# A change to a kernel

A Trainium2 kernel in raw Bass. Each change is traced through the code before it is run; then its result is given, and at the end why.

## The inputs

From the reference program:

~~~python
kernel_name = 'mk_dlrm_tower_d1_rec_r8_42eb0e'
~~~

The reference program's inputs, by name, type and shape:

~~~text
dense_ctx: float32 [512, 16]
ids: int32 [512, 39]
tbl_0: float32 [125000, 16]
tbl_1: float32 [12500, 16]
tbl_2: float32 [1250, 16]
tbl_3: float32 [1000, 16]
tbl_4: float32 [1250, 16]
tbl_5: float32 [1000, 16]
tbl_6: float32 [125000, 16]
tbl_7: float32 [1250, 16]
tbl_8: float32 [1250, 16]
tbl_9: float32 [125000, 16]
tbl_10: float32 [125000, 16]
tbl_11: float32 [12500, 16]
tbl_12: float32 [1250, 16]
tbl_13: float32 [125000, 16]
tbl_14: float32 [1000, 16]
tbl_15: float32 [125000, 16]
tbl_16: float32 [1250, 16]
tbl_17: float32 [1000, 16]
tbl_18: float32 [1250, 16]
tbl_19: float32 [1250, 16]
tbl_20: float32 [1000, 16]
tbl_21: float32 [1250, 16]
tbl_22: float32 [1000, 16]
tbl_23: float32 [125000, 16]
tbl_24: float32 [125000, 16]
tbl_25: float32 [1250, 16]
tbl_26: float32 [1250, 16]
tbl_27: float32 [125000, 16]
tbl_28: float32 [1000, 16]
tbl_29: float32 [125000, 16]
tbl_30: float32 [1250, 16]
tbl_31: float32 [1000, 16]
tbl_32: float32 [1250, 16]
tbl_33: float32 [1000, 16]
tbl_34: float32 [1250, 16]
tbl_35: float32 [125000, 16]
tbl_36: float32 [125000, 16]
tbl_37: float32 [1250, 16]
tbl_38: float32 [1250, 16]
W_top1: float32 [272, 512]
b_top1: float32 [512]
W_top2: float32 [512, 256]
b_top2: float32 [256]
W_top3: float32 [256, 1]
L0_rec_W0: float32 [1, 1521, 128]
L0_rec_W1: float32 [1, 4992, 128]
~~~

## The kernel

This version passes the check below. Parts that the changes do not touch are left out, as marked.

~~~python
from contextlib import ExitStack
import concourse.bass as bass
from concourse import mybir
F32 = mybir.dt.float32
BF16 = mybir.dt.bfloat16
F16 = mybir.dt.float16
F32R = mybir.dt.float32r
I32 = mybir.dt.int32
U8 = mybir.dt.uint8
ACT = mybir.ActivationFunctionType
ALU = mybir.AluOpType
B, M, D = 512, 39, 16
H = 128
CH = 128
NCH = B // CH
BB = 32
NB = CH // BB
GB = 8
NG = BB // GB
COLS = BB * D
P3 = 3 * M
PAIRS = M * (M + 1) // 2
NT = -(-PAIRS // 128)
FULL = NT - 1
LEFT = PAIRS - 128 * FULL
ROWS = [128] * FULL + [96]
DVE_ROUNDS = (1, 3, 5)
ACT_TO = [n - sum(m < n for m in DVE_ROUNDS) for n in range(NT + 1)]
DVE_TO = [n - ACT_TO[n] for n in range(NT + 1)]
LAG = 2
LAG1 = 4
CUTS = (0, 32, 39)
SEAMS = (1,)
SPLIT_AT = (4, 6)
TURNS = ((0, 5), (5, 11), (11, 16))
G_AT = 4
G_KEPT = 2
XT_AT = 3
SPREAD_AT = 4
MO = M + 1
QB = GB // 2
QC = MO * QB
HALF = D * QB
XBUFS = 3
K = NCH * NB
TILES = NT * K
RING = 4
RING2 = 8
HOT = 5
LATER = 4
DENSE, F1, F2 = 16, 512, 256
M1, M2 = F1 // 128, F2 // 128
SP = 125
VOCAB = [125000, 12500, 1250, 1000, 1250, 1000, 125000, 1250, 1250, 125000, 125000, 12500, 1250, 125000, 1000, 125000,
         1250, 1000, 1250, 1250, 1000, 1250, 1000, 125000, 125000, 1250, 1250, 125000, 1000, 125000, 1250, 1000, 1250,
         1000, 1250, 125000, 125000, 1250, 1250]
ORDER = [f for v in (1250, 1000) for f in range(M) if VOCAB[f] == v] + [f for f in range(M) if VOCAB[f] > 1250]
SETS = [(0, 8, 10), (8, 8, 10), (16, 9, 8)]
PAIRS_OF = [rows // 2 for _, _, rows in SETS]
E = 3 * 16
NS = 25
PARTS = (0, 3, 2, 2)
LATE_AT = (NT + 1, NT + 3)
LOOK_AT = 4
SLOTS = LATER * sum(PARTS)
HEAD_SLOTS = 16
PIECES = ((0, 16), (16, NS), (NS, M))
ACT_FIELDS = 5
def build_tower(nc, ids, tables, pair_w_a, pair_w_b, touches, select, w1, w_top1, w_dense, w_top2, b_top2, w_top3,
                dense_t, ident_b, ident_f, own_row, ident_h, row_ids, small_tables, y):
    with ExitStack() as ctx:
        def sb(name, shape, dt=F32):
            return ctx.enter_context(nc.sbuf_tensor(name, shape, dt))
        def bank(name):
            return ctx.enter_context(nc.psum_tensor(name, [128, 512], F32))
        def sem(name):
            return ctx.enter_context(nc.semaphore(name))
        ids_sb = sb("ids_sb", [128, NCH * M], I32)
        pair_w_hi = sb("pair_w_hi", [128, NT, H], F32R)
        pair_w_lo = sb("pair_w_lo", [128, FULL, H], F32R)
        sel = sb("sel", [P3, NT, 128], BF16)
        odd = sb("odd", [128, NCH, NS], I32)
        later_ids = sb("later_ids", [SP, SLOTS, CH], F16)
        row_id = sb("row_id", [SP, len(SETS), max(PAIRS_OF)])
        tab_parts0 = sb("tab_parts0", [SP, 8, 10, 3, D], BF16)
        tab_parts1 = sb("tab_parts1", [SP, 8, 10, 3, D], BF16)
        half_h = sb("half_h", [128, NCH, NS], F16)
        eye_h = sb("eye_h", [128, 128], F16)
        later_hot = sb("later_hot", [SP, HOT, LATER, CH], BF16)
        later_low = sb("later_low", [128, LATER * max(PARTS) * D], I32)
        wt1 = sb("wt1", [128, 2, F1])
        wtd = sb("wtd", [128, F1])
        wt2 = sb("wt2", [128, M1, F2])
        bt2 = sb("bt2", [128, M2])
        wt3 = sb("wt3", [128, M2])
        dense_sb = sb("dense_sb", [128, B])
        dense_h1 = sb("dense_h1", [128, M1, B - CH])
        idb = sb("idb", [128, 128], BF16)
        idf = sb("idf", [128, 128])
        emb = sb("emb", [128, NCH * M * D])
        rest = sb("rest", [128, M * D])
        later_looked = rest[:, 0:LATER * max(PARTS) * E].rearrange("b (f q d) -> b f q d", q=3, d=D)
        parts = sb("parts", [128, D, 3, M], BF16)
        x3 = sb("x3", [P3, 2, NB * NG * 2, D, QB], BF16)
        own = sb("own", [128, QB])
        xblk = sb("xblk", [128, XBUFS, NG, QB, MO])
        with ExitStack() as early:
            def sb_early(name, shape, dt=F32):
                return early.enter_context(nc.sbuf_tensor(name, shape, dt))
            wa = sb_early("wa", [128, NT, H])
            wb = sb_early("wb", [128, NT, H])
            touch = sb_early("touch", [128, NT, M])
            half_i = sb_early("half_i", [128, NCH, NS], I32)
            looked = sb_early("looked", [128, NS, 3, D])
            low_word = sb_early("low_word", [128, NS * D], I32)
            tab = [sb_early(f"tab{n}", [SP, w, rows, D]) for n, (_, w, rows) in enumerate(SETS)]
            tab_parts = [tab_parts0, tab_parts1, sb_early("tab_parts2", [SP, *SETS[2][1:], 3, D], BF16)]
            onehot = [sb_early(f"onehot{n}", [SP, PAIRS_OF[n], SETS[n][1], CH], BF16) for n in range(len(SETS))]
            pair_w = sb_early("pair_w", [128, NT, H])
        prod = sb("prod", [128, RING, COLS])
# ... lines 121 to 134 left out
        misc_bank = bank("misc_bank")
# ... lines 136 to 168 left out
        h1_sum = sem("h1_sum")
        gathered = [[sem(f"gathered{c}_{p}") for p in range(len(SPLIT_AT) if c else 1)] for c in range(NCH)]
        split_first_done = sem("split_first_done")
        split_left = sem("split_left")
# ... lines 173 to 187 left out
        xt_done = sem("xt_done")
        xblk_ones = sem("xblk_ones")
        xblk_done = sem("xblk_done")
        l1_done = sem("l1_done")
        later_spread = sem("later_spread")
        later_ids_ok = sem("later_ids_ok")
        later_hot_done = sem("later_hot_done")
        later_row = sem("later_row")
        x1_kept = sem("x1_kept")
        x1_turned = sem("x1_turned")
        x1_done = sem("x1_done")
        g_mm = sem("g_mm")
        g_act = sem("g_act")
        g_dve = sem("g_dve")
        z2_mm = sem("z2_mm")
        z2_done = sem("z2_done")
# ... lines 204 to 209 left out
        y_out = sem("y_out")
        def wait(eng, s, value):
            if value > 0:
                eng.wait_ge(s, value)
        def upper(ap):
            return ap.bitcast(BF16).rearrange("p (n two) -> p n two", two=2)[:, :, 1]
        def by_d(ap):
            return ap.rearrange("p (i d) -> p d i", d=D)
        def low_bytes(ap):
            return ap.rearrange("p f r d -> p (f r d)").bitcast(U8).rearrange(
                "p (n d four) -> p n four d", d=D, four=4)[:, :, 0:2, :]
        def pieces(c):
            return len(PIECES) + c * len(SPLIT_AT)
        def wait_whole(eng, c, f1):
            if c == 0 or PARTS[c]:
                eng.wait_ge(words_done, lookups(c) if c or f1 == M else sum(f + w <= f1 for f, w, _ in SETS))
            if c:
                for p in range(len(SPLIT_AT)):
                    if CUTS[p + 1] <= f1:
                        eng.wait_ge(gathered[c][p], 16 * (CUTS[p + 1] - max(CUTS[p], first_gathered(c))))
            elif f1 == M:
                eng.wait_ge(gathered[0][0], gathers(0))
        def piece(c, f1):
            return pieces(c - 1) + CUTS.index(f1) if c else [end for _, end in PIECES].index(f1) + 1
        def piece_of(c, f):
            return [f < end for end in CUTS[1:]].index(True) if c else 0
        def rows_before(n):
            return sum(PAIRS_OF[:n])
        def halved(bank):
            return bank[0:SP, :].bitcast(F16)
        def bank_fields(n):
            w = SETS[n][1]
            m = -(-w // 2)
            return (look_bank[n][0], 0, m), (look_bank[n][1], m, w - m)
        def looked_rows(bank, fields, row):
            return bank[:, 0:fields * 2 * E].rearrange("b (f r e) -> b f r e", r=2, e=E)[:, :, row, :]
        def nth(c, part):
            return sum(PARTS[:c]) + part
        def picks(c, part):
            return len(SETS) + nth(c, part) + 1
        def first_gathered(c):
            return LATER * PARTS[c] if c else NS
        def look_step(c, part):
            return ((c - 1) * NB + part + (c > 1)) * NT + LOOK_AT
        def look_at(n):
            return [(c, part) for c in range(1, NCH) for part in range(PARTS[c]) if look_step(c, part) == n]
        def looks_ahead_of(n):
            return sum(look_step(c, part) < n for c in range(1, NCH) for part in range(PARTS[c]))
        def hot_at(n):
            return [(c, part, r) for c in range(1, NCH) for part in range(PARTS[c]) for r in range(HOT)
                    if max(look_step(c, part) - 6 + r, 0) == n]
        def later_cols(f):
            return g_bank[f // 2][:, f % 2 * 2 * E:(f % 2 + 1) * 2 * E]
        def later_rows(half, row):
            return looked_rows(g_bank[half], 2, row)
        def turned_x1(k):
            return x1_banks[0 if k == K - 1 else k % 2]
        def lookups(c):
            return len(SETS) + sum(parts > 0 for parts in PARTS[:c + 1])
        def gathers(c):
            return 16 * (M - first_gathered(c))
        def turn_banks(c):
            return (x1_banks[0], misc_bank, pair_bank[0]) if c else (turn_bank, misc_bank, pair_bank[0])
        def turned_x(c, part):
            d0, d1 = TURNS[part]
            return (x3[:, c % 2, :, d0:d1, :].rearrange("p g d b -> p d g b"),
                    turn_banks(c)[part][0:P3, 0:(d1 - d0) * CH // 2].bitcast(BF16).rearrange(
                        "p (d g b) -> p d g b", g=NB * NG * 2, b=QB))
        def ended(k):
            return (k + 1) % NB == 0 and (k + 1) // NB in SEAMS
        def block_rows(k):
            return x3[:, k // NB % 2, k % NB * NG * 2:(k % NB + 1) * NG * 2, :, :].rearrange("p g d b -> p (g d b)")
        def hi(n):
            return prod_hi[0:ROWS[n % NT], n % RING2, :]
        def lo(n):
            return prod_lo[:, n % RING2, :] if n % NT < FULL else prod_hi[32:64, n % RING2, :]
        def g_cols(k, pair, half):
            b0 = (k % NB) * BB + pair * 2 * GB
            return g_sb[:, k // NB % 2, :, b0:b0 + 2 * GB].rearrange("p i (g h b) -> p i g h b", g=2, b=QB)[:, :, :, half, :]
        def g_out(k, pair, half):
            if k == K - 1 and pair == 1:
                return (turned_x1(k) if half else misc_bank)[:, 0:2 * QC]
            if pair == 1 and not ended(k):
                return x1_banks[k % 2][:, 0:2 * QC] if half else misc_bank[:, QC:3 * QC]
            return g_bank[half][:, 0:2 * QC]
        def g_bank_cols(k, pair, half):
            return g_out(k, pair, half).rearrange("p (g b i) -> p i g b", g=2, b=QB)
        def x1_halves(k):
            return (slice(0, COLS // 2), slice(COLS // 2, COLS)) if k == K - 1 else (slice(0, COLS),)
        block = ctx.enter_context(nc.Block())
        @block.sync
        def _(sp):
# ... lines 302 to 305 left out
            for n, (f0, w, rows) in enumerate(SETS):
                for at in (slice(0, 112), slice(112, SP)):
                    sp.dma_start(tab[n][at, :, :, :], small_tables[n][at]).then_inc(tab_in[n], 16)
            sp.dma_start(idb[:, :], ident_b).then_inc(small_in, 16)
# ... lines 310 to 335 left out
        def _(pool):
            pool.wait_ge(ids_in, 16)
            for c in range(NCH):
                for f in range(first_gathered(c), M):
                    at = (c * M + f) * D
                    pool.indirect_dma_start(
                        out=emb[:, at:at + D], out_offset=None, in_=tables[f],
                        in_offset=bass.IndirectOffsetOnAxis(ap=ids_sb[:, c * M + f:c * M + f + 1], axis=0),
                    ).then_inc(gathered[c][piece_of(c, f)], 16)
        @block.tensor
        def _(pe):
            def turn(c, part):
                pe.wait_ge(split_first_done, pieces(c))
                pe.wait_ge(split_mid, pieces(c))
                pe.wait_ge(split_done, pieces(c))
                kept = 2 * (c * NB - (1 if c in SEAMS else 2))
                if c and part == 0:
                    pe.wait_ge(g_dve, kept)
                if c and part == 1:
                    pe.wait_ge(g_act, kept)
                d0, d1 = TURNS[part]
                out = turn_banks(c)[part][0:P3, :].bitcast(BF16).rearrange("p (d b) -> p d b", b=CH)
# ... lines 358 to 360 left out
            def select_pair(n):
                k, t = divmod(n, NT)
                if n % (NT * NB) == 0:
                    pe.wait_ge(x3_a, 2 * (k // NB + 1))
                    pe.wait_ge(x3_b, k // NB + 1)
                wait(pe, sq_done, n - 1)
                pe.matmul(pair_bank[n % 2][0:ROWS[t], :], sel[:, t, 0:ROWS[t]], block_rows(k),
                          start=True, stop=True).then_inc(pair_sel, 1)
            def turn_x(k):
                wait(pe, xblk_done, k)
                pe.wait_ge(x3_b, k // NB + 1)
                wait(pe, g_act, 2 * (k - 1))
                for g in range(NG):
                    mm = pe.matmul(misc_bank[:, g * MO:g * MO + M], block_rows(k)[:, g * H:(g + 1) * H],
                                   sel[:, 0, 0:M], start=True, stop=True)
                mm.then_inc(xt_done, 1)
            def layer1(n):
                k, t = divmod(n, NT)
                pe.wait_ge(lo_done, n + 1)
                if t == 0:
                    wait(pe, x1_done, k - 1)
                    wait(pe, g_dve, 2 * (k - 1))
                    if k == 1:
                        pe.wait_ge(dense_act, 2)
                p = slice(0, ROWS[t])
                mm = pe.matmul(x1_banks[k % 2][:, :], pair_w_hi[p, t, :], hi(n), start=(t == 0), stop=(t == FULL))
                if t < FULL:
                    pe.matmul(x1_banks[k % 2][:, :], pair_w_hi[p, t, :], lo(n), start=False, stop=False)
                    mm = pe.matmul(x1_banks[k % 2][:, :], pair_w_lo[p, t, :], hi(n), start=False, stop=False)
                mm.then_inc(l1_done, 1)
            def turn_x1(k):
                pe.wait_ge(x1_kept, k + 1)
                if k == K - 1:
                    pe.wait_ge(g_dve, 2 * k)
                for g in range(NG):
                    if k == K - 1 and g == NG // 2:
                        pe.wait_ge(x1_kept, K + 1)
                    mm = pe.transpose(turned_x1(k)[:, g * H:(g + 1) * H], x1h[:, g * 128:(g + 1) * 128], idf[:, :])
                mm.then_inc(x1_turned, 1)
            def contract_d(k, pair):
                if k == 0 and pair == 0:
                    pe.wait_ge(dense_dve, 2)
                if pair == 0:
                    pe.wait_ge(x1_done, k + 1)
                    pe.wait_ge(xblk_done, k + 1 if ended(k) else min(k + 2, K))
                    pe.wait_ge(picked, len(SETS) + looks_ahead_of((k + 2) * NT))
                    wait(pe, g_act, 2 * k)
                    wait(pe, g_dve, 2 * k)
                elif k == K - 1:
                    pe.wait_ge(x1_done, K + 1)
                elif ended(k):
                    pe.wait_ge(g_act, 2 * k + 1)
                    pe.wait_ge(g_dve, 2 * k + 1)
                for at in range(2):
                    g = 2 * pair + at
                    for half in range(2):
                        rows = slice(half * HALF, (half + 1) * HALF)
                        mm = pe.matmul(g_out(k, pair, half)[:, at * QC:(at + 1) * QC], x1_t[rows, g * H:(g + 1) * H],
                                       xblk[rows, k % XBUFS, g, :, :].rearrange("p b i -> p (b i)"), start=True, stop=True)
                mm.then_inc(g_mm, 1)
            def look_up_later(c, part):
                pe.wait_ge(picked, len(SETS) + nth(c, part))
                pe.wait_ge(dense_dve, 2)
                wait(pe, g_act, 2 * (look_step(c, part) // NT - 1))
                wait(pe, g_dve, 2 * (look_step(c, part) // NT - 1))
                for r in range(HOT):
                    pe.wait_ge(later_hot_done, HOT * nth(c, part) + r + 1)
                    for f in range(LATER):
                        rows = tab_parts[part // 2][:, LATER * (part % 2) + f, 2 * r:2 * r + 2, :, :]
                        mm = pe.matmul(later_cols(f), later_hot[:, r, f, :],
                                       rows.rearrange("p r q d -> p (r q d)"), start=(r == 0 and f % 2 == 0),
                                       stop=(r == HOT - 1 and f % 2 == 1))
                    mm.then_inc(later_row, 1)
            def spread_later(q, bank):
                for s in range(8 * q, min(8 * q + 8, SLOTS)):
                    c = [s < LATER * sum(PARTS[:n + 1]) for n in range(NCH)].index(True)
                    f = s - LATER * sum(PARTS[:c])
                    mm = pe.transpose(halved(bank)[:, s % 8 * CH:(s % 8 + 1) * CH],
                                      half_h[:, c, f:f + 1].to_broadcast([128, SP]), eye_h[:, :])
                mm.then_inc(later_spread, 1)
            def layer2(c, i0, i1):
                if i0 == 0:
                    pe.wait_ge(g_act, 2 * NB * (c + 1))
                    pe.wait_ge(g_dve, 2 * NB * (c + 1))
                    wait(pe, y_kept, c)
                for i in range(i0, i1):
                    mm = pe.matmul(turn_bank[:, 0:CH], w1_sb[:, i, :], g_sb[:, c % 2, i, :], start=(i == 0), stop=(i == M - 1))
                if i1 == M:
                    mm.then_inc(z2_mm, 1)
            def columns(banks, m):
                return banks[m][:, m * CH:(m + 1) * CH]
            def h1_part(c, m, part, last=False):
                cols = slice(m * 128, (m + 1) * 128)
                w, rows = ((wtd[:, cols], dense_sb[:, c * CH:(c + 1) * CH]), (wt1[:, 0, cols], g_sb[:, c % 2, M, :]),
                           (wt1[:, 1, cols], z2[:, :]))[part]
                return pe.matmul(columns(h1_banks[last], m), w, rows, start=(part == (not last)), stop=(part == 2))
            def dense_part(m):
                pe.matmul(dense_bank[m][:, 0:B - CH], wtd[:, m * 128:(m + 1) * 128], dense_sb[:, 0:B - CH], start=True,
                          stop=True).then_inc(dense_mm, 1)
            def mlp1(c):
                pe.wait_ge(z2_done, c + 1)
                for m in range(M1):
                    for part in (1, 2):
                        mm = h1_part(c, m, part)
                    mm.then_inc(h1_mm, 1)
            def last_mlp1():
                for m in range(M1):
                    h1_part(NCH - 1, m, 1, True)
                pe.wait_ge(z2_done, NCH)
                for m in range(M1):
                    h1_part(NCH - 1, m, 2, True).then_inc(h1_mm, 1)
            def mlp2(c, last=False):
                if not last:
                    pe.wait_ge(h1_done, M1 * (c + 1))
                for m in range(M2):
                    for q in range(M1):
                        if last and m == 0:
                            pe.wait_ge(h1_done, M1 * c + q + 1)
                        mm = pe.matmul(columns(h2_banks[last], m), wt2[:, q, m * 128:(m + 1) * 128], h1[:, q, :],
                                       start=(q == 0), stop=(q == M1 - 1))
                    mm.then_inc(h2_mm, 1)
            def mlp3(c, last=False):
                if not last:
                    pe.wait_ge(h2_done, M2 * (c + 1))
                for q in range(M2):
                    if last:
                        pe.wait_ge(h2_done, M2 * c + q + 1)
                    mm = pe.matmul(y_bank[last][0:1, 0:CH], wt3[:, q:q + 1], h2[:, q, :], start=(q == 0),
                                   stop=(q == M2 - 1))
                mm.then_inc(y_mm, 1)
            def seam(c):
                n, k = c * NB * NT, c * NB
                for m in range(n - LAG1, n):
                    layer1(m)
                    if m % NT == G_AT:
                        contract_d(k - 2, 0)
                        contract_d(k - 2, 1)
                turn_x1(k - 1)
                contract_d(k - 1, 0)
                turn(c, 0)
                pe.wait_ge(xblk_done, k)
                turn(c, 1)
                pe.wait_ge(sq_done, n - 1)
                turn(c, 2)
                contract_d(k - 1, 1)
                select_pair(n)
                select_pair(n + 1)
                turn_x(k)
                layer2(c - 1, 0, 4)
                select_pair(n + 2)
                layer2(c - 1, 4, 8)
                select_pair(n + 3)
                layer2(c - 1, 8, 13)
            def step(n):
                c, j, t = n // (NT * NB), n // NT % NB, n % NT
                m = n - LAG1
                k, u = divmod(m, NT)
                if c in SEAMS and j == 0 and t < LAG1:
                    if t == 0:
                        seam(c)
                    return
                late = 1 <= c < NCH and j == 0
                if late and t == 0:
                    layer1(m)
                    layer1(m + 1)
                    pe.wait_ge(x1_done, n // NT - 1)
                    turn(c, 0)
                    pe.wait_ge(xblk_done, n // NT)
                    turn(c, 1)
                    pe.wait_ge(sq_done, n - 1)
                    turn(c, 2)
                    layer1(m + 2)
                if n < TILES:
                    select_pair(n)
                if m >= 0 and (not late or t >= LAG1):
                    layer1(m)
                if late and t == 1:
                    layer1(m + 2)
                if t == XT_AT and n < TILES:
                    turn_x(n // NT)
                if u == 0 and k >= 1 and not ended(k - 1):
                    turn_x1(k - 1)
                if u == G_AT and k >= 1 and not ended(k - 1):
                    contract_d(k - 1, 0)
                    contract_d(k - 1, 1)
                if n >= TILES:
                    return
                if n in LATE_AT:
                    pe.wait_ge(dense_act, 2)
                    pe.wait_ge(later_ids_ok, HEAD_SLOTS // 8 + LATE_AT.index(n))
                    spread_later(HEAD_SLOTS // 8 + LATE_AT.index(n), turn_bank)
                for part in look_at(n):
                    look_up_later(*part)
                if c in SEAMS and 13 + 3 * (NT * j + t - LAG1) < M:
                    layer2(c - 1, 13 + 3 * (NT * j + t - LAG1), min(16 + 3 * (NT * j + t - LAG1), M))
                if j == 2 and c >= 1 and c not in SEAMS:
                    layer2(c - 1, 3 * t, 3 * t + 3)
                if j == 3 and c >= 1 and t < 6 and c not in SEAMS:
                    layer2(c - 1, 21 + 3 * t, 24 + 3 * t)
                if j == 0 and c >= 2 and t == 2:
                    mlp1(c - 2)
                if j == 0 and c >= 2 and t == 6:
                    mlp2(c - 2)
                if j == 1 and c >= 2 and t == 3:
                    mlp3(c - 2)
            pe.wait_ge(eye_in, 16)
            pe.wait_ge(half_ok, 1)
            for f in range(NS):
                mm = pe.transpose(halved(id_bank[f // 8])[:, f % 8 * CH:(f % 8 + 1) * CH],
                                  half_h[:, 0, f:f + 1].to_broadcast([128, SP]), eye_h[:, :])
                if f % 8 == 7 or f == NS - 1:
                    mm.then_inc(id_spread, 1)
                if f == 7:
                    for q in range(HEAD_SLOTS // 8):
                        spread_later(q, later_id_bank[q])
            for n in range(len(SETS)):
                pe.wait_ge(tab_hi, n + 1)
                pe.wait_ge(tab_low, n + 1)
                if n == 1:
                    pe.wait_ge(later_ids_ok, 1)
                if n == 2:
                    pe.wait_ge(tab_low_rest, 1)
                    pe.wait_ge(onehot_done, rows_before(3))
                for r in range(PAIRS_OF[n]):
# ... lines 585 to 591 left out
                mm.then_inc(looked_up, 1)
            pe.wait_ge(later_ids_ok, HEAD_SLOTS // 8)
            pe.wait_ge(pair_w_in, 48)
            for w_pair in (wa, wb):
# ... lines 596 to 614 left out
            pe.wait_ge(idf_in, 16)
            for n in range(LAG1, NB * NT):
                step(n)
            pe.wait_ge(w1_in, 16)
            pe.wait_ge(mlp_in, 16 * 4)
            for n in range(NB * NT, TILES):
                step(n)
            step(TILES)
# ... lines 623 to 631 left out
            for m in range(M1):
                if m == M1 - 1:
                    pe.wait_ge(g_act, 2 * K)
                h1_part(NCH - 1, m, 0, True)
            layer2(NCH - 1, 0, M)
# ... lines 637 to 640 left out
        def _(dve):
            def split_rest(c, f0=0, f1=M):
                fields = slice(f0 * D, f1 * D)
                wait_whole(dve, c, f1)
                wait(dve, split_mid, pieces(c - 1) if c else 0)
                x = emb[:, c * M * D + f0 * D:c * M * D + f1 * D]
                dve.tensor_tensor(rest[:, fields], x, upper(x), ALU.subtract).then_inc(split_left, 1)
            def split_lo(c, f0=0, f1=M):
                fields = slice(f0 * D, f1 * D)
                dve.wait_ge(split_left, piece(c, f1))
                wait(dve, turned, len(TURNS) * c)
                dve.tensor_tensor(parts[:, :, 2, f0:f1], by_d(rest[:, fields]), by_d(upper(rest[:, fields])),
                                  ALU.subtract).then_inc(split_done, 1)
            def halve_ids():
                dve.wait_ge(ids_in, 16)
                small = ids_sb[:, :].rearrange("b (c f) -> b c f", c=NCH)[:, :, 0:NS]
                dve.tensor_scalar(half_i[:, :, :], small, 1, None, ALU.logical_shift_right).then_inc(ids_halved, 1)
                dve.wait_ge(ids_halved, 1)
                dve.tensor_copy(half_h[:, :, :], half_i[:, :, :]).then_inc(half_ok, 1)
                dve.tensor_scalar(odd[:, :, :], small, 1, None, ALU.bitwise_and).then_inc(odd_ok, 1)
            def one_hot(n):
                w = SETS[n][1]
                dve.wait_ge(id_spread, n + 1 if w == 8 else n + 2)
                for r in range(PAIRS_OF[n]):
                    for f0 in range(0, w, 8):
                        f1 = min(f0 + 8, w)
                        last = dve.tensor_scalar(onehot[n][:, r, f0:f1, :].rearrange("p w b -> p (w b)"),
                                                 halved(id_bank[n + f0 // 8])[:, 0:(f1 - f0) * CH], row_id[:, n, r:r + 1],
                                                 None, ALU.is_equal)
                    last.then_inc(onehot_done, 1)
            def keep_low_rest():
                dve.wait_ge(tab_in[2], 32)
                dve.tensor_copy(tab_parts[2][:, ACT_FIELDS:, :, 1:3, :].rearrange("p f r q d -> p (f r) q d"),
                                low_bytes(tab[2][:, ACT_FIELDS:, :, :])).then_inc(tab_low_rest, 1)
            def pick(n):
                dve.wait_ge(odd_ok, 1)
                dve.wait_ge(looked_ok, n + 1)
                for bank, first, fields in bank_fields(n):
                    f0 = SETS[n][0] + first
                    last = dve.copy_predicated(looked[:, f0:f0 + fields, :, :].rearrange("b f q d -> b f (q d)"),
                                               odd[:, 0, f0:f0 + fields].unsqueeze(2).to_broadcast([128, fields, E]),
                                               looked_rows(bank, fields, 1))
                last.then_inc(picked, 1)
            def pick_later(c, part):
                dve.wait_ge(looked_ok, picks(c, part))
                for half in range(2):
                    f0 = LATER * part + 2 * half
                    last = dve.copy_predicated(later_looked[:, f0:f0 + 2, :, :].rearrange("b f q d -> b f (q d)"),
                                               odd[:, c, f0:f0 + 2].unsqueeze(2).to_broadcast([128, 2, E]),
                                               later_rows(half, 1))
                last.then_inc(picked, 1)
            def words(n, c=0):
                f0, w = (0, LATER * PARTS[c]) if c else SETS[n][:2]
                done = lookups(c) if c else n + 1
                dve.wait_ge(picked, picks(c, PARTS[c] - 1) if c else n + 1)
                low, words_in = (later_low[:, 0:w * D], later_looked[:, 0:w, :, :]) if c else (
                    low_word[:, f0 * D:(f0 + w) * D], looked[:, f0:f0 + w, :, :])
                dve.scalar_tensor_tensor(low.rearrange("b (f d) -> b f d", d=D), words_in[:, :, 2, :], 256.0,
                                         words_in[:, :, 1, :], ALU.mult, ALU.add).then_inc(low_ok, 1)
                dve.wait_ge(low_ok, done)
                at = (c * M + f0) * D
                dve.tensor_tensor(emb[:, at:at + w * D].bitcast(I32).rearrange("b (f d) -> b f d", d=D),
                                  words_in[:, :, 0, :].bitcast(I32), low.rearrange("b (f d) -> b f d", d=D),
                                  ALU.bitwise_or).then_inc(words_done, 1)
            def keep_turned(c):
                for part in (0, 2):
                    dve.wait_ge(turned, len(TURNS) * c + part + 1)
                    dve.tensor_copy(*turned_x(c, part)).then_inc(x3_a, 1)
            def later_one_hot(c, part, r):
                at = HOT * nth(c, part) + r
                s = LATER * nth(c, part)
                dve.wait_ge(later_ids_ok, s // 8 + 1)
                wait(dve, later_row, at + 1 - HOT)
                dve.tensor_scalar(later_hot[:, r, :, :].rearrange("p w b -> p (w b)"),
                                  later_ids[:, s:s + LATER, :].rearrange("p w b -> p (w b)"),
                                  row_id[:, 0, r:r + 1], None, ALU.is_equal).then_inc(later_hot_done, 1)
            def round_hi(n):
                k, t = divmod(n, NT)
                dve.wait_ge(sq_done, n + 1)
                wait(dve, l1_done, n + 1 - RING2)
                dve.tensor_copy(hi(n), prod[0:ROWS[t], n % RING, :]).then_inc(hi_dve, 1)
            def take_lo(n):
                k, t = divmod(n, NT)
                if t in DVE_ROUNDS:
                    dve.wait_ge(hi_dve, len(DVE_ROUNDS) * k + DVE_TO[t + 1])
                else:
                    dve.wait_ge(hi_act, (NT - len(DVE_ROUNDS)) * k + ACT_TO[t + 1])
                wait(dve, l1_done, n + 1 - RING2)
                rows = slice(0, 128) if t < FULL else slice(32, 64)
                dve.tensor_tensor(lo(n), prod[rows, n % RING, :], prod_hi[rows, n % RING2, :],
                                  ALU.subtract).then_inc(lo_done, 1)
            def tile(n):
                if n < TILES + 1 and (n - 1) % NT in DVE_ROUNDS:
                    round_hi(n - 1)
                if LAG <= n < TILES + LAG and not (n % (NT * NB) == 0 and NT * NB <= n < TILES or n % (NT * NB) == 1 and NT * NB <= n < TILES):
                    take_lo(n - LAG)
            def spread_x(k):
                dve.wait_ge(xt_done, k + 1)
                wait(dve, g_mm, 2 * (k - XBUFS + 1))
                x_turned = misc_bank[:, 0:NG * MO].rearrange("p (g i) -> p g i", g=NG)[:, :, 0:M]
                dve.tensor_tensor(xblk[:, k % XBUFS, :, :, 0:M], x_turned.unsqueeze(2).to_broadcast([128, NG, QB, M]),
                                  own[:, :].unsqueeze(1).unsqueeze(3).to_broadcast([128, NG, QB, M]),
                                  ALU.mult).then_inc(xblk_done, 1)
            def keep_g(k, pair):
                dve.wait_ge(g_mm, 2 * k + pair + 1)
                dve.tensor_copy(g_cols(k, pair, 1), g_bank_cols(k, pair, 1)).then_inc(g_dve, 1)
            def relu1(c, last=False):
                if last:
                    for m in range(M1):
                        dve.wait_ge(h1_mm, M1 * c + m + 1)
                        dve.tensor_scalar(h1[:, m, :], h1_banks[1][m][:, m * CH:(m + 1) * CH], 0.0, None,
                                          ALU.max).then_inc(h1_done, 1)
                    return
                dve.wait_ge(dense_act, 2)
# ... lines 755 to 758 left out
                dve.wait_ge(h1_sum, c + 1)
                dve.tensor_scalar(h1[:, :, :], h1[:, :, :], 0.0, None, ALU.max).then_inc(h1_done, M1)
            def step(n):
                c, j, t = n // (NT * NB), n // NT % NB, n % NT
                k = n // NT
                splits = j == 3 and c + 1 < NCH
                looks = PARTS[c + 1] if c + 1 < NCH else 0
                seam = c in SEAMS and j == 0
                if c >= 1 and j == 0 and t == 0:
                    keep_turned(c)
                    if seam:
                        keep_g(k - 1, 1)
                    else:
                        take_lo(n - 1)
                tile(n)
                for part in look_at(n - 1):
                    pick_later(*part)
                if t == G_KEPT and k >= 2 and not ended(k - 1) and not ended(k - 2):
                    keep_g(k - 2, 0)
                    keep_g(k - 2, 1)
                if j == 0 and c >= 2 and t == 4:
                    relu1(c - 2)
                if t == SPREAD_AT:
                    spread_x(k)
                for part in hot_at(n):
                    later_one_hot(*part)
                if look_at(n - 2) and look_at(n - 2)[0][1] == looks - 1:
                    words(0, c + 1)
                for p in range(len(SPLIT_AT) - 1):
                    if splits and t == SPLIT_AT[p]:
                        split_rest(c + 1, CUTS[p], CUTS[p + 1])
                    if splits and t == SPLIT_AT[p] + 1:
                        split_lo(c + 1, CUTS[p], CUTS[p + 1])
                if splits and t == NT - 1:
                    take_lo(n - 1)
                    if c + 1 in SEAMS:
                        take_lo(n)
                        keep_g(k - 1, 0)
                        keep_g(k - 1, 1)
                    split_rest(c + 1, *CUTS[-2:])
                    split_lo(c + 1, *CUTS[-2:])
                    if c + 1 in SEAMS:
                        keep_g(k, 0)
            def keep_dense(m):
                dve.wait_ge(dense_mm, m + 1)
                dve.tensor_copy(dense_h1[:, m, :], dense_bank[m][:, 0:B - CH]).then_inc(dense_dve, 1)
# ... lines 805 to 836 left out
            keep_dense(1)
            for n in range(NB * NT):
                step(n)
            dve.wait_ge(mlp_in, 16 * 4)
            for n in range(NB * NT, TILES):
                step(n)
            tile(TILES)
            tile(TILES + 1)
            keep_g(K - 2, 0)
            keep_g(K - 2, 1)
# ... lines 847 to 851 left out
        def _(act):
            def keep_turned(c):
                act.wait_ge(turned, len(TURNS) * c + 2)
                act.activation(*turned_x(c, 1), ACT.Copy).then_inc(x3_b, 1)
            def split_first(c, f0=0, f1=M):
                wait_whole(act, c, f1)
                wait(act, turned, len(TURNS) * c)
                act.activation(parts[:, :, 0, f0:f1],
                               by_d(upper(emb[:, c * M * D + f0 * D:c * M * D + f1 * D])), ACT.Copy).then_inc(split_first_done, 1)
            def split_second(c, f0=0, f1=M):
                act.wait_ge(split_left, piece(c, f1))
                wait(act, turned, len(TURNS) * c)
                act.activation(parts[:, :, 1, f0:f1],
                               by_d(upper(rest[:, f0 * D:f1 * D])), ACT.Copy).then_inc(split_mid, 1)
            def square(n):
                t = n % NT
                act.wait_ge(pair_sel, n + 1)
                wait(act, lo_done, n + 1 - RING)
                act.activation(prod[0:ROWS[t], n % RING, :], pair_bank[n % 2][0:ROWS[t], :], ACT.Square).then_inc(sq_done, 1)
            def round_hi(n):
                act.wait_ge(sq_done, n + 1)
                wait(act, l1_done, n + 1 - RING2)
                act.activation(hi(n), prod[0:ROWS[n % NT], n % RING, :], ACT.Copy).then_inc(hi_act, 1)
            def tile(n):
                if n == 1:
                    round_hi(0)
                if n < TILES:
                    square(n)
                if n >= 2 and (n - 1) % NT not in DVE_ROUNDS and not (n % (NT * NB) == 0 and n < TILES):
                    round_hi(n - 1)
            def keep_x1h(k):
                act.wait_ge(l1_done, NT * (k + 1))
                wait(act, x1_turned, k)
                for cols in x1_halves(k):
                    act.activation(x1h[:, cols], x1_banks[k % 2][:, cols], ACT.Copy).then_inc(x1_kept, 1)
            def keep_x1(k):
                act.wait_ge(x1_turned, k + 1)
                wait(act, g_mm, 2 * k)
                for cols in x1_halves(k):
                    act.activation(x1_t[:, cols], turned_x1(k)[:, cols], ACT.Copy).then_inc(x1_done, 1)
            def keep_g(k, pair):
                act.wait_ge(g_mm, 2 * k + pair + 1)
                act.activation(g_cols(k, pair, 0), g_bank_cols(k, pair, 0), ACT.Copy).then_inc(g_act, 1)
            def keep_z2(c):
                act.wait_ge(z2_mm, c + 1)
                act.activation(z2[:, :], turn_bank[:, 0:CH], ACT.Copy).then_inc(z2_done, 1)
            def relu2(c, last=False):
                for m in range(M2):
                    act.wait_ge(h2_mm, M2 * c + (m + 1 if last else M2))
                    act.activation(h2[:, m, :], h2_banks[last][m][:, m * CH:(m + 1) * CH], ACT.Relu,
                                   bias=bt2[:, m:m + 1]).then_inc(h2_done, 1)
            def keep_y(c, last=False):
                act.wait_ge(y_mm, c + 1)
                act.activation(y_sb[:, c * CH:(c + 1) * CH], y_bank[last][0:1, 0:CH], ACT.Copy).then_inc(y_kept, 1)
            def keep_later_ids(q, bank):
                act.wait_ge(later_spread, q + 1)
                s0, s1 = 8 * q, min(8 * q + 8, SLOTS)
                act.activation(later_ids[:, s0:s1, :].rearrange("p w b -> p (w b)"), halved(bank)[:, 0:(s1 - s0) * CH],
                               ACT.Copy).then_inc(later_ids_ok, 1)
            def step(n):
                c, j, t = n // (NT * NB), n // NT % NB, n % NT
                k = n // NT
                splits = j == 3 and c + 1 < NCH
                if t == 0 and j == 0 and c >= 2:
                    keep_z2(c - 2)
                if c >= 1 and j == 0 and t == 0:
                    keep_turned(c)
                    if c in SEAMS:
                        keep_g(k - 1, 1)
                for part in look_at(n - 1):
                    keep_looked_later(*part)
                tile(n)
                if t == 3 and k >= 1 and not ended(k - 1):
                    keep_x1h(k - 1)
                if t == G_KEPT and k >= 2 and not ended(k - 1) and not ended(k - 2):
                    keep_g(k - 2, 0)
                    keep_g(k - 2, 1)
                if t == 5 and k >= 1 and not ended(k - 1):
                    keep_x1(k - 1)
                if t == 1 and j == 1 and c >= 2:
                    relu2(c - 2)
                if t == 4 and j == 1 and c >= 2:
                    keep_y(c - 2)
                if n - 1 in LATE_AT:
                    keep_later_ids(HEAD_SLOTS // 8 + LATE_AT.index(n - 1), turn_bank)
                for p in range(len(SPLIT_AT) - 1):
                    if splits and t == SPLIT_AT[p]:
                        split_first(c + 1, CUTS[p], CUTS[p + 1])
                    if splits and t == SPLIT_AT[p] + 1:
                        split_second(c + 1, CUTS[p], CUTS[p + 1])
                if splits and t == NT - 1:
                    if c + 1 in SEAMS:
                        round_hi(n)
                        keep_g(k - 1, 0)
                        keep_g(k - 1, 1)
                        keep_x1h(k)
                        keep_x1(k)
                    split_first(c + 1, *CUTS[-2:])
                    split_second(c + 1, *CUTS[-2:])
                    if c + 1 in SEAMS:
                        keep_g(k, 0)
                    else:
                        round_hi(n)
            def keep_dense(m):
                act.wait_ge(dense_mm, m + 1)
                act.activation(dense_h1[:, m, :], dense_bank[m][:, 0:B - CH], ACT.Copy).then_inc(dense_act, 1)
            def keep_table(n):
                act.wait_ge(tab_in[n], 32)
                f, r = SETS[n][1:]
                act.activation(tab_parts[n][:, :, :, 0, :].rearrange("p f r d -> p (f r) d"),
                               upper(tab[n][:, :, :, :].rearrange("p f r d -> p (f r d)")).rearrange("p (n d) -> p n d", d=D),
                               ACT.Copy).then_inc(tab_hi, 1)
                mine = slice(0, f if n < 2 else ACT_FIELDS)
                act.activation(tab_parts[n][:, mine, :, 1:3, :].rearrange("p f r q d -> p (f r) q d"),
                               low_bytes(tab[n][:, mine, :, :]), ACT.Copy).then_inc(tab_low, 1)
            def keep_looked_up(n):
                act.wait_ge(looked_up, n + 1)
                for bank, first, fields in bank_fields(n):
                    f0 = SETS[n][0] + first
                    last = act.activation(looked[:, f0:f0 + fields, :, :].rearrange("b f q d -> b f (q d)"),
                                          looked_rows(bank, fields, 0), ACT.Copy)
                last.then_inc(looked_ok, 1)
            def keep_looked_later(c, part):
                act.wait_ge(later_row, HOT * (nth(c, part) + 1))
                act.wait_ge(split_done, pieces(c - 1))
                for half in range(2):
                    f0 = LATER * part + 2 * half
                    last = act.activation(later_looked[:, f0:f0 + 2, :, :].rearrange("b f q d -> b f (q d)"),
                                          later_rows(half, 0), ACT.Copy)
                last.then_inc(looked_ok, 1)
# ... lines 982 to 999 left out
            keep_dense(3)
            for n in range(LAG1 + 1, NB * NT):
                step(n)
            act.wait_ge(mlp_in, 16 * 4)
            for n in range(NB * NT, TILES):
                step(n)
            tile(TILES)
            keep_z2(NCH - 2)
            keep_g(K - 2, 0)
# ... lines 1009 to 1018 left out
def kernel(**inputs):
# ... lines 1020 to 1025 left out
    def give(name, a):
        arrays[name] = np.ascontiguousarray(a)
        args.append(nc.dram_tensor(name, arrays[name].shape, mybir.dt.from_np(arrays[name].dtype),
                                   kind="ExternalInput").ap())
        return args.pop()
# ... lines 1031 to 1033 left out
    tables = [give(f"tbl_{f}", x[f"tbl_{f}"]) for f in ORDER]
    small_tables = [give(f"small_{n}", np.stack([x[f"tbl_{f}"].reshape(SP, rows, D) for f in ORDER[f0:f0 + w]], axis=1))
                    for n, (f0, w, rows) in enumerate(SETS)]
    row_ids = np.zeros((SP, len(SETS), max(PAIRS_OF)), np.float32)
    for n, pairs in enumerate(PAIRS_OF):
        row_ids[:, n, :pairs] = np.arange(SP * pairs).reshape(SP, pairs)
    row_ids = give("row_ids", row_ids)
    i, j = np.triu_indices(M, 1)
# ... lines 1042 to 1047 left out
    for copy in range(3):
        n = np.arange(128 * FULL if copy else 0, PAIRS)
        t, r = n // 128, n % 128 + 32 * copy
        w_a[t, r], w_b[t, r] = w0[at[i[n]] * M + at[j[n]]], w0[at[j[n]] * M + at[i[n]]]
# ... lines 1052 to 1073 left out
    own_row = give("own_row", np.tile(np.eye(QB, dtype=np.float32), (128 // QB, 1)))
    y = nc.dram_tensor("y", (1, B), F32, kind="ExternalOutput").ap()
# ... lines 1076 to 1080 left out
~~~

## The check

Each version is built for the chip and then run in the instruction-level simulator with its race detector on. The run must end, and the outputs must be finite and agree with the reference within bounds. A version can fail by a data race, a semaphore race, a deadlock, NaN or inf, wrong values, a read of memory that it has not written, or a refusal by the build. The simulator fills memory that was never written with NaN and refuses most reads of bytes that still belong to an earlier tile.

## Change 1, to the kernel above

~~~diff
--- before.py
+++ after.py
@@ -35,8 +35,8 @@
 TURNS = ((0, 5), (5, 11), (11, 16))
 G_AT = 4
 G_KEPT = 2
-XT_AT = 3
-SPREAD_AT = 4
+XT_AT = 4
+SPREAD_AT = 5
 MO = M + 1
 QB = GB // 2
 QC = MO * QB
@@ -60,7 +60,8 @@
 E = 3 * 16
 NS = 25
 PARTS = (0, 3, 2, 2)
-LATE_AT = (NT + 1, NT + 3)
+LATE_AT = (NT + 1, 2 * NT + 3)
+IDS_HELD = 24
 LOOK_AT = 4
 SLOTS = LATER * sum(PARTS)
 HEAD_SLOTS = 16
@@ -80,7 +81,7 @@
         pair_w_lo = sb("pair_w_lo", [128, FULL, H], F32R)
         sel = sb("sel", [P3, NT, 128], BF16)
         odd = sb("odd", [128, NCH, NS], I32)
-        later_ids = sb("later_ids", [SP, SLOTS, CH], F16)
+        later_ids = sb("later_ids", [SP, IDS_HELD, CH], F16)
         row_id = sb("row_id", [SP, len(SETS), max(PAIRS_OF)])
         tab_parts0 = sb("tab_parts0", [SP, 8, 10, 3, D], BF16)
         tab_parts1 = sb("tab_parts1", [SP, 8, 10, 3, D], BF16)
@@ -250,14 +251,14 @@
         def first_gathered(c):
             return LATER * PARTS[c] if c else NS
         def look_step(c, part):
-            return ((c - 1) * NB + part + (c > 1)) * NT + LOOK_AT
+            return ((c - 1) * NB + part + (c > 1 and PARTS[c] < 3)) * NT + LOOK_AT
         def look_at(n):
             return [(c, part) for c in range(1, NCH) for part in range(PARTS[c]) if look_step(c, part) == n]
         def looks_ahead_of(n):
             return sum(look_step(c, part) < n for c in range(1, NCH) for part in range(PARTS[c]))
         def hot_at(n):
             return [(c, part, r) for c in range(1, NCH) for part in range(PARTS[c]) for r in range(HOT)
-                    if max(look_step(c, part) - 6 + r, 0) == n]
+                    if max(look_step(c, part) - 6 + r, (c - 1) * NB * NT) == n]
         def later_cols(f):
             return g_bank[f // 2][:, f % 2 * 2 * E:(f % 2 + 1) * 2 * E]
         def later_rows(half, row):
@@ -421,8 +422,10 @@
             def look_up_later(c, part):
                 pe.wait_ge(picked, len(SETS) + nth(c, part))
                 pe.wait_ge(dense_dve, 2)
-                wait(pe, g_act, 2 * (look_step(c, part) // NT - 1))
-                wait(pe, g_dve, 2 * (look_step(c, part) // NT - 1))
+                k = look_step(c, part) // NT
+                kept = 2 * k if k and ended(k - 1) else 2 * (k - 1)
+                wait(pe, g_act, kept)
+                wait(pe, g_dve, kept)
                 for r in range(HOT):
                     pe.wait_ge(later_hot_done, HOT * nth(c, part) + r + 1)
                     for f in range(LATER):
@@ -538,6 +541,8 @@
                     layer1(m + 2)
                 if t == XT_AT and n < TILES:
                     turn_x(n // NT)
+                for part in look_at(n):
+                    look_up_later(*part)
                 if u == 0 and k >= 1 and not ended(k - 1):
                     turn_x1(k - 1)
                 if u == G_AT and k >= 1 and not ended(k - 1):
@@ -549,8 +554,6 @@
                     pe.wait_ge(dense_act, 2)
                     pe.wait_ge(later_ids_ok, HEAD_SLOTS // 8 + LATE_AT.index(n))
                     spread_later(HEAD_SLOTS // 8 + LATE_AT.index(n), turn_bank)
-                for part in look_at(n):
-                    look_up_later(*part)
                 if c in SEAMS and 13 + 3 * (NT * j + t - LAG1) < M:
                     layer2(c - 1, 13 + 3 * (NT * j + t - LAG1), min(16 + 3 * (NT * j + t - LAG1), M))
                 if j == 2 and c >= 1 and c not in SEAMS:
@@ -708,8 +711,8 @@
                     dve.tensor_copy(*turned_x(c, part)).then_inc(x3_a, 1)
             def later_one_hot(c, part, r):
                 at = HOT * nth(c, part) + r
-                s = LATER * nth(c, part)
-                dve.wait_ge(later_ids_ok, s // 8 + 1)
+                dve.wait_ge(later_ids_ok, LATER * nth(c, part) // 8 + 1)
+                s = LATER * nth(c, part) % IDS_HELD
                 wait(dve, later_row, at + 1 - HOT)
                 dve.tensor_scalar(later_hot[:, r, :, :].rearrange("p w b -> p (w b)"),
                                   later_ids[:, s:s + LATER, :].rearrange("p w b -> p (w b)"),
@@ -906,6 +909,9 @@
             def keep_later_ids(q, bank):
                 act.wait_ge(later_spread, q + 1)
                 s0, s1 = 8 * q, min(8 * q + 8, SLOTS)
+                if s1 > IDS_HELD:
+                    act.wait_ge(later_hot_done, HOT * PARTS[1])
+                    s0, s1 = s0 - IDS_HELD, s1 - IDS_HELD
                 act.activation(later_ids[:, s0:s1, :].rearrange("p w b -> p (w b)"), halved(bank)[:, 0:(s1 - s0) * CH],
                                ACT.Copy).then_inc(later_ids_ok, 1)
             def step(n):
@@ -920,9 +926,12 @@
                         keep_g(k - 1, 1)
                 for part in look_at(n - 1):
                     keep_looked_later(*part)
-                tile(n)
                 if t == 3 and k >= 1 and not ended(k - 1):
+                    square(n)
                     keep_x1h(k - 1)
+                    round_hi(n - 1)
+                else:
+                    tile(n)
                 if t == G_KEPT and k >= 2 and not ended(k - 1) and not ended(k - 2):
                     keep_g(k - 2, 0)
                     keep_g(k - 2, 1)
~~~

### Trace

1. The hunks, in order.
 - `XT_AT` 3→4, `SPREAD_AT` 4→5: steps of `turn_x` (PE, misc_bank, xt_done) and `spread_x` (DVE, xblk, xblk_done).
 - `LATE_AT` (8,10)→(8,17), with NT=7; new `IDS_HELD`=24.
 - `later_ids` shrinks from 28 slots to 24.
 - `look_step` and `hot_at` formulas.
 - `look_up_later`: g_act and g_dve waits through `kept`.
 - PE `step`: `look_up_later` moves ahead of turn_x1 and contract_d.
 - `later_one_hot`: slot index modulo 24.
 - `keep_later_ids`: wrap, plus a wait on later_hot_done.
 - ACT `step`: at t==3, keep_x1h goes between square and round_hi.

2. Constants: PAIRS=780, NT=7, FULL=6, NB=4, K=16, TILES=112, LAG1=4, SEAMS=(1,), SLOTS=28. One chunk is 28 tiles, so the seam is at n=28 and k=4.

3. Question: is `turn_x` still issued once per block? An ordinary block calls it by `if t == XT_AT and n < TILES: turn_x(n // NT)`, now at t=4. For the seam, `seam(1)` runs at n=28 and contains `turn_x(k)` with k=4. The steps that seam replaces are skipped by `if c in SEAMS and j == 0 and t < LAG1: ... return`, which covers t=0..3, so n=28..31. With the old XT_AT=3, n=31 returned and only the seam's call remained. With XT_AT=4, n=32 has c=1, j=0, t=4; 4<4 is false, so it does not return and `turn_x(32 // 7)` = turn_x(4) is issued a second time. Nothing in the diff removes the seam's call.

4. What the second call waits for: `wait(pe, xblk_done, k)` is xblk_done≥4, already demanded in the seam; `x3_b`≥2, already met; g_act≥6, already met. None of them needs spread_x(4), which raises xblk_done to 5. The call writes `misc_bank[:, g * MO:g * MO + M]` for four g and increments xt_done. Counting from one call per block, the seam's call makes xt_done 5 and the repeat makes it 6.

5. Question: does anything else order the repeat against its reader? `spread_x(4)` runs at DVE step 33 (t=5). It waits xt_done≥5, which the seam's call meets, and g_mm≥2*(4-3+1)=4, met by contract_d(1). It reads `misc_bank[:, 0:NG * MO]`. Before it, DVE does tile(32), that is round_hi(31) and take_lo(30), and tile(33), that is take_lo(31). Those need sq_done≥32, hence only pair_sel 32, from select_pair(31) in the seam. The repeat sits in PE step 32, after select_pair(32) and layer1(28). Those two do not wait for spread_x(4), and DVE need not wait for them. DVE may read while PE rewrites the same columns. The values written are equal, but the accesses are unordered and lie in one PSUM bank. The Trainium skill's PSUM page states that a TensorE write and a VectorE read of one bank and quadrant at once raise a collision; the chip does not arbitrate.

6. Does the surplus increment last? spread_x(5) at n=40 waits xt_done≥6. That is already met by the repeat of turn_x(4), not by turn_x(5) at PE step 39. So spread_x(5) may read misc_bank before or during turn_x(5). The same shift affects every later k: spread_x(k) is released by turn_x(k-1). turn_x(5) waits only xblk_done≥5, from spread_x(4). Thus there is an unordered read and write for each of blocks 5..15, with stale x possible. All xt_done increments come from PE in its order, so this is a count fault that shows as a data race rather than as competing increments.

7. At the start, PE's main loop begins `for n in range(LAG1, NB * NT)`, so step(4) now issues turn_x(0) itself. Whether the preamble, lines 596 to 614, also issues it is left out; the verdict does not need it.

8. `later_ids` wrap. q=2 fills slots 16..23 from PE step 8. q=3 is spread at PE step 17, which waits later_ids_ok≥3, so q=2 has been read out of turn_bank. ACT step 18 has s1=28>24, waits later_hot_done≥15 and writes slots 0..3. The earlier readers of those slots are the (1,0) one-hots, counts 1..5, so the wait covers them. The next reader is nth=6: 24//8+1=4 on later_ids_ok and s=24%24=0. nth=5 reads 20..23. The indices close in bounds, and each slot is written before it is read.

9. Does the later_hot_done wait block? (1,2) has look_step 18, so its one-hots fall at DVE steps 12..16. The last one, at=14, needs later_row≥10, which the lookup at PE step 11 gives. ACT step 18 therefore comes after producers that do not need it. layer2(0) later writes turn_bank after g_act≥8; the keep_g calls giving that count are behind keep_later_ids on ACT's FIFO queue. No cycle.

10. look_step: c=2 and 3 have PARTS=2<3, so the steps stay 39, 46, 67, 74. hot_at for c=2 starts at 33, above its floor of 28, and for c=3 at 61, above 56. c=1 has floor 0 as before. `kept`: lookup blocks are 0, 1, 2, 5, 6, 9, 10, and ended(k-1) holds only for k=4, so the wait values are unchanged.

11. Moving look_up_later ahead of turn_x1: at t=4, u=0, and contract_d runs at u=4, t=1, so no g_bank writer crosses the lookup in the step. The wait 2*(k-1) for lookup block k is satisfied by keep_g at t=2 of the same block.

12. ACT t==3: keep_x1h(k-1) waits l1_done≥7k; its last layer1 is PE step 7k+3 and needs lo of tile 7k-1, whose ACT rounding (t=6) is before this step. round_hi(n-1) with (n-1)%7=2 is not a DVE round, so it matches what tile(n) would issue. No deadlock shows.

13. Ranking: the repeated turn_x(4) at n=32 is visible on the printed lines, is independent of data, and leaves misc_bank accesses unordered; the advanced xt_done count repeats that fault in blocks 5 to 15. The stale values it can cause come after the race. The forecast is that the race detector stops the run over misc_bank between PE and DVE just after the seam.

Verdict before the run: it fails with a data race (chance of passing: 4 in 100).

### Result

The version failed with a data race.

~~~text
PsumBankConflict: PSUM bank conflict (core 0): DVE READ(misc_bank) and the earlier PE WRITE(misc_bank) both use PSUM bank 7, partitions 0-31, and nothing orders them: the earlier instruction is PE instruction #476 and engine DVE is only synchronized with PE instructions through #463.
Prior Instruction I-1072 :  PE Matmult out=[dt.float32@misc_bank_set+120:[[512, 128], [1, 39]]] in=[dt.bfloat16@sel_set:[[896, 117], [1, 39]], dt.bfloat16@x3_set+2432:[[4096, 117], [1, 128]]] start_tensor_calc=True stop_tensor_calc=True tile_size=(128, 128) tile_position=(0, 0)  update:S[xt_done]++1
Current Instruction I-2595 : DVE TensorTensor wait:S[g_mm]>=4 out=[dt.float32@xblk_set+640:[[1920, 128], [40, 16], [1, 39]]] in=[dt.float32@misc_bank_set:[[512, 128], [40, 4], [0, 4], [1, 39]], dt.float32@own_set:[[4, 128], [0, 4], [1, 4], [0, 39]]] op=AluOpType.mult  update:S[xblk_done]++1
~~~

## Trying a fix

Steps 3 to 5 found it. PE #476 is the repeated turn_x(4)'s last matmul (misc_bank column 120); DVE's g_mm>=4 marks spread_x(4), and #463 is select_pair(31), 13 PE instructions earlier. The repair must leave block 4 one turn_x; guarding step keeps the seam's proven order.

~~~diff
--- before.py
+++ after.py
@@ -540,5 +540,5 @@
                 if late and t == 1:
                     layer1(m + 2)
-                if t == XT_AT and n < TILES:
+                if t == XT_AT and n < TILES and not (c in SEAMS and j == 0):
                     turn_x(n // NT)
                 for part in look_at(n):
~~~

Block 4 now issues turn_x once, so xt_done reaches k + 1 exactly when turn_x(k) ends and spread_x(k) waits for its own block through block 15. The left-out preamble might also issue turn_x(0). That is unlikely: a surplus count from block 0 would leave spread_x(3) unordered with turn_x(3), an earlier fault than the reported one. The id wrap, moved lookup and moved keep_x1h keep their waits, so a second fault seems less likely than a pass. Chance of passing: 85 in 100.

The patched version passed the check.

The run confirms that a single `turn_x(4)`, in the seam, clears the fault; it was not run on a chip. The guard cures it and adds no order, but block 4 does not take up `XT_AT = 4`. Dropping the seam's `turn_x(k)` is another place. The try's remark on the preamble rests on left-out lines; the pass agrees with it, since a surplus from block 0 would still have left `spread_x(3)` unordered with `turn_x(3)`.

## Why change 1 failed

A PE write and a DVE read of one PSUM bank on the same partitions must be ordered; that rule comes from the message. Before the change, `XT_AT = 3` lay inside the seam's early return for t=0 to 3, so n=31 was skipped and the seam's call stood alone. The Trainium skill's PSUM page says that such accesses at once collide, so on a chip the read can return wrong data if they overlap (not run).

The trace in hindsight. The forecast was right; steps 3 to 5 decided it. False: step 6, "spread_x(5) may read misc_bank before or during turn_x(5)" and "for each of blocks 5..15", the latter repeated in 13 as "blocks 5 to 15". In blocks 5, 6, 9 and 10 `pick_later` precedes `spread_x`, and its `looked_ok` follows a lookup issued after `turn_x(k)`, so those are ordered; 7, 8 and 11 to 15 have no lookup. Step 6, "waits only xblk_done≥5": `turn_x(5)` also waits x3_b≥2 and g_act≥8. Step 11, "at t=2 of the same block": for k=5 the count 8 comes from the seam's `keep_g(3, 1)`, and for k=0 and k=1 the count is not positive, so `wait` issues nothing. Step 12, "PE step 7k+3": in blocks 8 and 12 it is 7k+1. The count in step 4 leaned on left-out preamble lines. The 13-instruction gap only places the repeat; that the patched version passes is what supports the count.

To carry over. When a change moves the step at which something is issued, check each special-case block that replaces some steps and issues the same work itself: its early return must still cover the new step, or one of the two calls must go; otherwise the work runs twice and shifts its semaphore count.
